# A change to a kernel

A Trainium2 kernel in raw Bass. Each change is traced through the code before it is run; then its result is given, and at the end why.

## The inputs

From the reference program:

~~~python
kernel_name = 'mk_decoder_preln_d1_seqx_r4_d31f13'
~~~

The reference program's inputs, by name, type and shape:

~~~text
x: float32 [4, 512, 256]
ctx_1024: float32 [4, 1024, 256]
L0_attn_Wq: float32 [256, 1024]
L0_attn_bq: float32 [1024]
L0_attn_Wkv: float32 [256, 256]
L0_attn_bkv: float32 [256]
L0_attn_Wo: float32 [1024, 256]
L0_xattn_norm_w: float32 [256]
L0_xattn_norm_b: float32 [256]
L0_xattn_norm1_w: float32 [256]
L0_xattn_norm1_b: float32 [256]
L0_xattn_Wq: float32 [256, 256]
L0_xattn_bq: float32 [256]
L0_xattn_Wk: float32 [256, 256]
L0_xattn_bk: float32 [256]
L0_xattn_Wv: float32 [256, 256]
L0_xattn_bv: float32 [256]
L0_xattn_Wo: float32 [256, 256]
L0_xattn_bo: float32 [256]
L0_ffn_w_router: float32 [256, 64]
L0_ffn_b_router: float32 [64]
L0_ffn_we_gate: float32 [64, 256, 128]
L0_ffn_we_up: float32 [64, 256, 128]
L0_ffn_we_down: float32 [64, 128, 256]
L0_ffn_ws_gate: float32 [256, 128]
L0_ffn_ws_up: float32 [256, 128]
L0_ffn_ws_down: float32 [128, 256]
~~~

## The kernel

This version passes the check below. Parts that the changes do not touch are left out, as marked.

~~~python
import concourse.bass as bass
from concourse import mybir
from contextlib import ExitStack
F32 = mybir.dt.float32
F32R = mybir.dt.float32r
BF16 = mybir.dt.bfloat16
I32 = mybir.dt.int32
U32 = mybir.dt.uint32
ALU = mybir.AluOpType
ACT = mybir.ActivationFunctionType
AX = mybir.AxisListType
P = 128
B, T, D = 4, 512, 256
NT, DC = T // P, D // P
H, HD = 8, 128
S, XH, XE = 1024, 16, 16
SC = S // P
HG, NG = 4, 4
W = P // HG
E, F, K = 64, 128, 8
GR = 8
EPS = 1e-5
SELF_SCALE = float(HD) ** -0.5
CROSS_SCALE = float(XE) ** -0.5
ROUTED = 2.5
NEG = -1e30
REGION = B * T + P
TILES = B * T * K // P + E
P_AT = [P * i * (i + 1) // 2 for i in range(NT)]
PT_AT = [0, 512, 896, 1152]
TRI = P * NT * (NT + 1) // 2
BANK = 512
NORMS = 5
BLOCKS = 4
RING = 4
SLOTS = 4
AHEAD = 7
FIELDS = 4
ROWS_IN = E * REGION + P
ROWS_OUT = TILES * P
FFN_LOADS = 5
CROSS_LOADS = 8 + 2 * DC + 3 * HG
FIRST_MAX_UNIT = 4
HALF = K // 2
N_CONST = 8
class Signal:
    def __init__(self, sem, per_batch, step=1):
        self.sem, self.per_batch, self.step = sem, per_batch, step
    def value(self, b, k):
        return b * (self.per_batch * self.step) + k * self.step
def build(nc, a, out):
    ctx = ExitStack()
    with ctx:
        def sb(name, shape, dt=F32):
            return ctx.enter_context(nc.sbuf_tensor(name, shape, dt))
        def sem(name):
            return ctx.enter_context(nc.semaphore(name))
        def signal(name, per_batch, step=1):
            return Signal(sem(name), per_batch, step)
        X = sb("residual", [P, B * NT, D])
# ... lines 61 to 78 left out
        C = sb("context", [P, SC, D])
# ... lines 80 to 96 left out
        VX = sb("cross_v", [P, SC, XH, XE + 1])
# ... lines 98 to 103 left out
        KS = [sb(f"k_stack{i}", [P, HG, S], F32R) for i in range(2)]
        QS = [sb(f"q_stack{i}", [P, HG, T], F32R) for i in range(2)]
        MP = sb("max_halves", [P, 2, NT, HG])
        MX = sb("max_columns", [P, NT, HG, W])
        PX = [sb(f"cross_probs{i}", [P, 2, T]) for i in range(2)]
        q_whole = sb("q_whole", [P, T])
        QR = [sb(f"q_rows{i}", [P, XE, W]) for i in range(2)]
        OR = sb("out_rows", [P, XE, W])
        RG = sb("cross_row_inv", [P, XE])
        xn = sb("normed", [P, NT, D])
        xnT = sb("normed_t", [P, DC, T])
        QT = [sb(f"q_t{i}", [P, T]) for i in range(2)]
        KT = sb("k_t", [P, T])
        V = sb("v", [P, NT, HD])
        PR = [sb(f"probs{i}", [P, TRI]) for i in range(2)]
        PT = sb("probs_t", [P, TRI])
        wide = sb("wide", [P, H * T])
        OT = wide[:].rearrange("p (h t) -> p h t", h=H)
        CT = wide[:, 0:DC * S].rearrange("p (c s) -> p c s", c=DC)
        O = wide[:, DC * S:DC * S + NT * D].rearrange("p (i d) -> p i d", i=NT)
# ... lines 124 to 135 left out
        region1 = sb("region1", [P, E])
# ... lines 137 to 139 left out
        def in_probs(which, n, inner):
            return PR[which][:, n * NT * E:(n + 1) * NT * E].rearrange(inner, i=NT, g=GR)
        SCR = in_probs(0, 0, "p (i g e) -> p i (g e)")
        SWB = in_probs(0, 1, "p (i g e) -> p i (g e)")
        SRT = in_probs(0, 2, "p (i g e) -> p i g e")
        CMP = in_probs(0, 3, "p (i g e) -> p i g e")
        CMQ = in_probs(0, 4, "p (i g e) -> p i g e")
        SEL = in_probs(1, 0, "p (i g e) -> p i (g e)")
        GS = sb("group_scores", [P, NT, GR])
        TOP = sb("top_scores", [P, NT, K])
        SEL16 = sb("selected16", [P, NT, E], BF16)
        WSUM = sb("weight_sum", [P, NT])
        CNT = sb("expert_counts", [P, E])
        def beside(col, n):
            return PR[1][:, NT * E + col:NT * E + col + n]
        BASE = beside(7 * E, E)
        V8 = sb("slots_sorted", [P, NT, K])
        IDXB = sb("batch_slots", [P, NT, K], U32)
        SLOT1 = sb("token_slots_1", [P, B * NT, K])
        IDX = sb("token_results", [P, B * NT, K], U32)
        WTS = sb("token_weights", [P, B * NT, K])
        ZERO = beside(8 * E, D)
        TF = beside(2 * E, E)
        TI = beside(3 * E, E).bitcast(I32)
        CUM = beside(4 * E, E)
        NEED = beside(5 * E, E).bitcast(I32)
        DD = BASE
        COUNT_I = beside(6 * E, E).bitcast(I32)
        IND = beside(0, 2 * E).rearrange("p (h e) -> p h e", h=2)
        TE = sb("tile_expert", [P, 2])
        TX = sb("tile_excess", [P, 2])
        TBF = sb("tile_fields_f", [P, 2, FIELDS])
        TB = sb("tile_fields", [P, 2, FIELDS], I32)
        TROW = PT[0:1, 0:2 * P * FIELDS].bitcast(I32)
        w_ring = wide[:, 0:RING * 3 * D].rearrange("p (s n) -> p s n", s=RING)
        SG = [wide[:, 3072 + i * F:3072 + (i + 1) * F] for i in range(2)]
        HH = [wide[:, 3328 + i * F:3328 + (i + 1) * F] for i in range(2)]
        HT = [wide[:, 3584 + i * P:3584 + (i + 1) * P] for i in range(2)]
        XS = [PX[0][:].rearrange("p a t -> p (a t)")[:, i * D:(i + 1) * D] for i in range(SLOTS)]
        XT = [PX[1][:].rearrange("p a t -> p (a t)")[:, i * D:(i + 1) * D] for i in range(SLOTS)]
        OS = [QR[i // 2][:].rearrange("p m w -> p (m w)")[:, (i % 2) * D:(i % 2 + 1) * D] for i in range(SLOTS)]
        G = [C[:, j, :] for j in range(K)]
        EQ = QR[0][:].rearrange("p m w -> p (m w)").rearrange("p (j e) -> p j e", e=E)
        s_gate = q_whole[:]
        s_hid = OR[:].rearrange("p m w -> p (m w)")
        rows_in = nc.dram_tensor("rows_in", (ROWS_IN, D), F32, kind="Internal").ap()
        rows_out = nc.dram_tensor("rows_out", (ROWS_OUT, D), F32, kind="Internal").ap()
        table = nc.dram_tensor("tile_rows", (2 * P, FIELDS), I32, kind="Internal").ap()
        PS = ctx.enter_context(nc.psum_tensor("psum", [P, 8 * BANK], F32))
        def bank(n, lo=0, hi=BANK):
            return PS[:, n * BANK + lo:n * BANK + hi]
        S_PS = [bank(3, 384, 512), bank(4, 0, 256), bank(3, 0, 384), bank(2)]
        T_PS = [bank(5), bank(6, 0, 384), bank(1, 0, 256), bank(6, 384, 512)]
# ... lines 193 to 253 left out
        s_zero = sem("zero_rows_ready")
# ... lines 255 to 262 left out
        s_ix = signal("slots_ready", 1)
        s_scat = signal("rows_scattered", NT * K, 16)
        e_ld = [sem(f"tile_loaded{i}") for i in range(SLOTS)]
        e_st = [sem(f"tile_stored{i}") for i in range(SLOTS)]
        e_T = sem("tile_transposed")
        e_XT = sem("tile_t_ready")
        e_GU = sem("gate_up_ready")
        e_SG = sem("silu_ready")
        e_H = sem("hidden_ready")
        e_HP = sem("hidden_transposed")
        e_HT = sem("hidden_t_ready")
        e_D = sem("down_ready")
        e_O = sem("tile_out_ready")
        w_dma = [sem(f"weights_landing{i}") for i in range(2)]
        w_ready = sem("weights_ready")
        s_tab = sem("table_made")
        s_tabc = sem("table_step")
        s_idx = sem("result_row_step")
        s_tabd = sem("table_stored")
        s_tabl = sem("table_loaded")
        s_tabn = sem("table_zero_tile")
# ... lines 284 to 288 left out
        def _(sp):
# ... lines 290 to 293 left out
            sp.dma_start(peT[:], a["position_t"]).then_inc(ld_small, 16)
            sp.dma_start(bq[:], a["L0_attn_bq"].rearrange("(h p) -> p h", p=P), allow_slow_non_contiguous=True).then_inc(ld_small, 16)
            sp.dma_start(bkv[:], a["L0_attn_bkv"].rearrange("(h p) -> p h", p=P), allow_slow_non_contiguous=True).then_inc(ld_small, 16)
            sp.dma_start(wo[:], a["L0_attn_Wo"].rearrange("(h p) n -> p h n", p=P)).then_inc(ld_wo, 16)
            for i in range(1, B):
                sp.dma_start(X[:, i * NT:(i + 1) * NT, :], xv[i]).then_inc(ld_x[i], 16)
            def stack(b, g):
                sp.wait_ge(s_lo.sem, s_lo.value(b, 3 * g + 3))
                for j in range(HG):
                    done = s_stack[g % 2][j].sem
                    for t, (kp, qp) in enumerate(((k_hi, q_hi), (k_lo, q_hi), (k_hi, q_lo), (k_lo, q_lo))):
                        rows, head = slice(W * t, W * t + W), slice(W * j, W * j + W)
                        sp.dma_start(KS[g % 2][rows, j, :].bitcast(F32), kp[head, :].bitcast(F32)).then_inc(done, 16)
                        sp.dma_start(QS[g % 2][rows, j, :].bitcast(F32), qp[head, :].bitcast(F32)).then_inc(done, 16)
            def stack_max(b, g):
                sp.wait_ge(s_mh.sem, s_mh.value(b, g + 1))
                for j in range(HG):
                    sp.dma_start(QS[g % 2][XE:XE + 1, j, :].bitcast(F32),
                                 m_hi[W * j + XE:W * j + XE + 1, :].bitcast(F32)).then_inc(s_aug.sem, 16)
                sp.wait_ge(s_ml.sem, s_ml.value(b, g + 1))
                for j in range(HG):
                    sp.dma_start(QS[g % 2][2 * W + XE:2 * W + XE + 1, j, :].bitcast(F32),
                                 m_lo[W * j + XE:W * j + XE + 1, :].bitcast(F32)).then_inc(s_aug.sem, 16)
# ... lines 317 to 329 left out
            for j in range(HG):
                for b_g, v in ((bq_g, a["L0_xattn_bq"]), (bk_g, a["L0_xattn_bk"])):
                    sp.dma_start(b_g[W * j:W * j + XE, :], v.rearrange("(g j e) -> j e g", j=HG, e=XE)[j],
                                 allow_slow_non_contiguous=True).then_inc(ld_cross, 16)
                sp.dma_start(bk_g[W * j + XE:W * j + XE + 1, :], ones4[j:j + 1, :]).then_inc(ld_cross, 16)
            sp.dma_start(wr[:], a["L0_ffn_w_router"].rearrange("(c p) n -> p c n", p=P)).then_inc(ld_ffn, 16)
# ... lines 336 to 339 left out
            with sp.Fori(0, B) as b:
                stack(b, 0)
                for g in range(NG):
                    stack_max(b, g)
                    if g + 1 < NG:
                        stack(b, g + 1)
            sp.wait_ge(s_tab, 1)
            sp.dma_start(table.rearrange("(h p) f -> p h f", h=2), TB[:]).then_inc(s_tabd, 16)
            sp.wait_ge(s_tabd, 16)
            sp.dma_start(TROW, table.rearrange("(o t) f -> o (t f)", o=1)).then_inc(s_tabl, 16)
            sp.wait_ge(s_tabl, 16)
            sp.dma_start(rows_in[E * REGION:ROWS_IN, :], ZERO).then_inc(s_zero, 16)
            sp.wait_ge(s_zero, 16)
            sp.wait_ge(s_scat.sem, s_scat.value(B, 1))
            def field(t, f, top):
                return sp.value_load(TROW[0:1, bass.ds(t * FIELDS + f, 1)], min_val=0, max_val=top)
            def load_tile(t, slot, freed):
                row = field(t, 0, E * REGION)
                expert = field(t, 3, E)
                if freed is not None:
                    sp.wait_ge(e_T, freed)
                sp.wait_ge(w_ready, expert)
                sp.dma_start(XS[slot], rows_in[bass.ds(row, P), :]).then_inc(e_ld[slot], 16)
            def store_tile(t, slot):
                sp.wait_ge(e_O, t + 3)
                sp.dma_start(rows_out[bass.ds(t * P, P), :], OS[slot]).then_inc(e_st[slot], 16)
            for t in range(AHEAD):
                load_tile(t, t % SLOTS, t - SLOTS + 1 if t >= SLOTS else None)
            with sp.Fori(0, TILES // SLOTS) as n:
                for u in range(SLOTS):
                    load_tile(n * SLOTS + u + AHEAD, (u + AHEAD) % SLOTS, n * SLOTS + u + AHEAD - SLOTS + 1)
                    store_tile(n * SLOTS + u, u)
            ov = out.rearrange("b (i p) d -> (b i) p d", p=P)
            with sp.Fori(0, B * NT) as t:
                sp.wait_ge(s_fin, t + 1)
# ... lines 375 to 377 left out
        def _(pool):
# ... lines 379 to 387 left out
            nc.gpsimd.memset(MX[:], 0.0).then_inc(s_vones, 1)
            pool.wait_ge(s_const0, 2)
            nc.gpsimd.affine_select(out=ident[:], in_=ident[:], compare_op=ALU.not_equal, fill=1.0,
                                    base=0, pattern=[[-1, P]], channel_multiplier=1).then_inc(s_const, 1)
# ... lines 392 to 395 left out
            nc.gpsimd.memset(before16[:], 1.0).then_inc(s_const0, 1)
            nc.gpsimd.iota(region_i, pattern=[[REGION, E]], base=1, channel_multiplier=0).then_inc(s_const0, 1)
            nc.gpsimd.iota(tile_i[:], pattern=[[P, 2]], base=0, channel_multiplier=1).then_inc(s_const0, 1)
            pool.wait_ge(s_const, 3)
            nc.gpsimd.tensor_copy(ident16[:], ident[:]).then_inc(s_const, 1)
            pool.wait_ge(s_const0, 6)
            nc.gpsimd.affine_select(out=lower8[:], in_=lower8[:], compare_op=ALU.is_gt, fill=0.0,
                                    base=0, pattern=[[1, GR], [-1, GR]], channel_multiplier=0).then_inc(s_const, 1)
            nc.gpsimd.affine_select(out=before16[:], in_=before16[:], compare_op=ALU.is_gt, fill=0.0,
                                    base=0, pattern=[[1, P]], channel_multiplier=-1).then_inc(s_const, 1)
            nc.gpsimd.tensor_copy(region1[:], region_i).then_inc(s_const, 1)
            nc.gpsimd.tensor_copy(tile_no[:], tile_i[:]).then_inc(s_const0, 1)
            nc.gpsimd.memset(CNT[:], 0.0).then_inc(s_const0, 1)
            pool.dma_start(table[0:P, 0:2], tile_i[:]).then_inc(s_scat.sem, 16)
            with pool.Fori(0, B) as b:
                pool.wait_ge(s_var.sem, s_var.value(b, 1))
                nc.gpsimd.tensor_tensor(rstd[:, 0:NT], vep[:, 0:NT], mhalf[:, 0:NT], ALU.pow).then_inc(s_rstd.sem, 1)
                pool.wait_ge(s_cvar.sem, s_cvar.value(b, 1))
                nc.gpsimd.tensor_tensor(c_rstd[:], c_vep[:], mhalf[:], ALU.pow).then_inc(s_crstd.sem, 1)
                pool.wait_ge(s_crstd.sem, s_crstd.value(b, 1))
                nc.gpsimd.tensor_tensor(pool_scratch[:], mhalf[:, 0:1], mhalf[:, 0:1], ALU.mult)
                for i in range(SC):
# ... lines 418 to 420 left out
                for n in range(1, NORMS):
                    pool.wait_ge(s_var.sem, s_var.value(b, n + 1))
                    nc.gpsimd.tensor_tensor(rstd[:, 0:NT], vep[:, 0:NT], mhalf[:, 0:NT], ALU.pow).then_inc(s_rstd.sem, 1)
                pool.wait_ge(s_ix.sem, s_ix.value(b, 1))
                nc.gpsimd.tensor_tensor(pool_scratch2[:], mhalf[:, 0:1], mhalf[:, 0:1], ALU.mult)
                for i in range(NT):
                    for j in range(K):
                        nc.gpsimd.indirect_dma_start(
                            out=rows_in, out_offset=bass.IndirectOffsetOnAxis(ap=IDXB[:, i, j:j + 1], axis=0),
                            in_=xr[:, i, :], in_offset=None).then_inc(s_scat.sem, 16)
            gate, up, down = a["L0_ffn_we_gate"], a["L0_ffn_we_up"], a["L0_ffn_we_down"]
            pool.wait_ge(s_tab, 1)
            pool.wait_ge(s_scat.sem, s_scat.value(B, 1))
            def load_expert(e, slot, parity):
                w = w_ring[:, slot, 0:4 * F].rearrange("p (c n) -> p c n", c=DC)
                last_row = pool.value_load(COUNT_I[0:1, bass.ds(e, 1)], min_val=0, max_val=B * T)
                pool.dma_start(w[:, :, 0:F], gate[e].rearrange("(c p) n -> p c n", p=P)).then_inc(w_dma[parity], 16)
                pool.dma_start(w[:, :, F:2 * F], up[e].rearrange("(c p) n -> p c n", p=P)).then_inc(w_dma[parity], 16)
                pool.dma_start(w_ring[:, slot, 4 * F:4 * F + D], down[e]).then_inc(w_dma[parity], 16)
                pool.dma_start(rows_in[bass.ds(e * REGION + last_row, P), :], ZERO).then_inc(w_dma[parity], 16)
            def landed(parity, value):
                pool.wait_ge(w_dma[parity], value)
                nc.gpsimd.sem_inc(w_ready, 1)
            for e in range(RING):
                load_expert(e, e, e % 2)
                if e:
                    landed((e - 1) % 2, 64 * ((e - 1) // 2 + 1))
            with pool.Fori(1, E // RING) as n:
                for u in range(RING):
                    need = pool.value_load(NEED[0:1, bass.ds(n * RING + u - RING, 1)], min_val=1, max_val=TILES + 1)
                    pool.wait_ge(e_D, need)
                    load_expert(n * RING + u, u, u % 2)
                    landed((u + 1) % 2, n * (64 * RING // 2) + 64 * ((u + 1) // 2))
            landed((E - 1) % 2, 64 * E // 2)
            for i in range(SLOTS):
                pool.wait_ge(e_st[i], 16 * (TILES // SLOTS + 1))
            nc.gpsimd.sem_inc(g_use, K)
            pool.wait_ge(s_idx, 4 * B * NT)
            with pool.Fori(0, B) as n:
                pool.wait_ge(g_use, n * (NT * K) + K)
                nc.gpsimd.tensor_copy(IDXB[:].rearrange("p i j -> p (i j)"),
                                      IDX[:, bass.ds(n * NT, NT), :].rearrange("p i j -> p (i j)")).then_inc(s_tabn, 1)
                pool.wait_ge(s_tabn, n + 1)
                for i in range(NT):
                    for j in range(K):
                        if j % HALF == 0:
                            at = 2 * i + j // HALF
                            pool.wait_ge(g_use, n * (NT * K) + i * K + j + HALF)
                            nc.gpsimd.tensor_tensor(carry[:, at:at + 1], mhalf[:, 0:1], mhalf[:, 0:1], ALU.mult)
                        nc.gpsimd.indirect_dma_start(
                            out=G[j], out_offset=None, in_=rows_out,
                            in_offset=bass.IndirectOffsetOnAxis(ap=IDXB[:, i, j:j + 1], axis=0)).then_inc(g_ld[j], 16)
        @block.scalar
        def _(act):
            act.wait_ge(ld_small, 48)
            act.wait_ge(ld_cross, CROSS_LOADS * 16)
            context = a["ctx_1024"].rearrange("b (i p) d -> b p i d", p=P)
            with act.Fori(0, B) as b:
                act.wait_ge(s_batch, b + 1)
                act.dma_start(C[:], context[b]).then_inc(ld_ctx.sem, 16)
                act.wait_ge(s_kv.sem, s_kv.value(b, 1))
                nc.scalar.copy(V[:].rearrange("p i d -> p (i d)"), bank(1)).then_inc(s_kva.sem, 1)
                def probs_t(h):
                    act.wait_ge(s_t.sem, s_t.value(b, h + 1))
                    if h:
                        act.wait_ge(s_pv.sem, s_pv.value(b, h))
                    for j in (1, 2, 3):
                        n = T - P * j
                        last = nc.scalar.copy(PT[:, PT_AT[j]:PT_AT[j] + n], T_PS[j])
                    last.then_inc(s_pta.sem, 1)
                def attn_t(h):
                    act.wait_ge(s_pv.sem, s_pv.value(b, h + 1))
                    nc.scalar.activation(OT[:, h, :], bank(7), ACT.Identity, bias=bkv[:, 1:2]).then_inc(s_oe.sem, 1)
# ... lines 494 to 514 left out
                def high_parts(g):
# ... lines 516 to 519 left out
                    for half in range(2):
                        act.wait_ge(s_pk[half].sem, s_pk[half].value(b, g + 1))
                        nc.scalar.activation(k_hi[:, half * T:(half + 1) * T], bank(half), ACT.Identity,
                                             bias=bk_g[:, g:g + 1]).then_inc(s_hi.sem, 1)
                    act.wait_ge(s_pq.sem, s_pq.value(b, g + 1))
                    nc.scalar.activation(q_hi[:], bank(7), ACT.Identity, bias=bq_g[:, g:g + 1]).then_inc(s_hi.sem, 1)
                    if g:
                        act.wait_ge(s_qr.sem, s_qr.value(b, g))
                    nc.scalar.activation(q_whole[:], bank(7), ACT.Identity, bias=bq_g[:, g:g + 1]).then_inc(s_qw.sem, 1)
                def max_high(g):
                    act.wait_ge(s_mT.sem, s_mT.value(b, g + 1))
                    if g:
                        act.wait_ge(s_aug.sem, s_aug.value(b, g))
                    nc.scalar.mul(m_hi[:], bank(2), -1.0).then_inc(s_mh.sem, 1)
                act.wait_ge(s_scat.sem, s_scat.value(b, 1))
                high_parts(0)
                for g in range(NG):
# ... lines 537 to 539 left out
                    for u in range(SC * 2):
                        n = g * SC * 2 + u
                        act.wait_ge(s_st.sem, s_st.value(b, n + 1))
                        if n >= 2:
                            act.wait_ge(s_pvx.sem, s_pvx.value(b, n - 1))
                        pair = PS[:, (2 + 2 * (u % 2)) * BANK:(4 + 2 * (u % 2)) * BANK]
                        nc.scalar.activation(PX[u % 2][:].rearrange("p j l -> p (j l)"), pair, ACT.Exp,
                                             scale=CROSS_SCALE).then_inc(s_ex.sem, 1)
                act.wait_ge(s_lg.sem, s_lg.value(b, 1))
                nc.scalar.activation(SCR.rearrange("p i e -> p (i e)"), bank(0, 0, NT * E), ACT.Exp,
                                     scale=-1.0).then_inc(s_ez.sem, 1)
                act.wait_ge(s_gu.sem, s_gu.value(b, 1))
                nc.scalar.activation(s_gate, bank(2), ACT.Silu).then_inc(s_sg.sem, 1)
            for i in range(SLOTS):
                nc.scalar.sem_inc(e_st[i], 16)
            nc.scalar.sem_inc(e_O, 2)
            with act.Fori(0, TILES // SLOTS) as n:
                for u in range(SLOTS):
                    t = n * SLOTS + u
                    act.wait_ge(e_GU, t + 1)
                    nc.scalar.activation(SG[u % 2], bank(2 + u % 2, 0, F), ACT.Silu).then_inc(e_SG, 1)
                    act.wait_ge(e_HP, t + 1)
                    nc.scalar.copy(HT[u % 2], bank(4 + u % 2, 0, P)).then_inc(e_HT, 1)
                    act.wait_ge(e_D, t + 2)
                    act.wait_ge(e_st[u], n * 16 + 16)
                    nc.scalar.copy(OS[u], bank(6 + u % 2, 0, D)).then_inc(e_O, 1)
        @block.vector
        def _(dve):
            dve.wait_ge(s_const, N_CONST)
            dve.wait_ge(ld_small, 48)
# ... lines 570 to 576 left out
            with dve.Fori(0, B) as b:
                n_links = [0]
                def link(ins):
                    n_links[0] += 1
                    ins.then_inc(s_dve.sem, 1)
                def linked():
                    dve.wait_ge(s_dve.sem, s_dve.value(b, n_links[0]))
                def settle():
                    linked()
                    link(nc.vector.memset(scratch[:], 0.0))
# ... lines 587 to 601 left out
                def x_row(i):
                    return X[:, b * NT + i, :]
                def xn_row(i):
                    return xn[:, i, :]
# ... lines 606 to 618 left out
                def q_t(h):
                    dve.wait_ge(s_q.sem, s_q.value(b, h + 1))
                    if h >= 2:
                        dve.wait_ge(s_s.sem, s_s.value(b, h - 1))
                    nc.vector.scalar_tensor_tensor(QT[h % 2][:], bank(0), bq[:, h:h + 1], peT[:],
                                                   ALU.add, ALU.add).then_inc(s_qe.sem, 1)
                def probs_t(h):
                    dve.wait_ge(s_t.sem, s_t.value(b, h + 1))
                    if h:
                        dve.wait_ge(s_pv.sem, s_pv.value(b, h))
                    nc.vector.tensor_copy(PT[:, 0:T], T_PS[0]).then_inc(s_ptd.sem, 1)
# ... lines 630 to 657 left out
                def affine(first, w, bias):
                    for c in range(DC):
                        last = nc.vector.tensor_scalar(xnT[:, c, :], bank(first + c), w[:, c:c + 1], bias[:, c:c + 1],
                                                       ALU.mult, ALU.add)
                    last.then_inc(s_xnTe.sem, 1)
# ... lines 663 to 671 left out
                def low_parts(g):
                    for half in range(2):
                        dve.wait_ge(s_hi.sem, s_hi.value(b, 3 * g + half + 1))
                        cols = slice(half * T, (half + 1) * T)
                        nc.vector.scalar_tensor_tensor(k_lo[:, cols], bank(half), bk_g[:, g:g + 1],
                                                       k_hi[:, cols].bitcast(F32), ALU.add, ALU.subtract).then_inc(s_lo.sem, 1)
                    dve.wait_ge(s_qw.sem, s_qw.value(b, g + 1))
                    nc.vector.tensor_tensor(q_lo[:], q_whole[:], q_hi[:].bitcast(F32), ALU.subtract).then_inc(s_lo.sem, 1)
                    if g >= 2:
                        dve.wait_ge(s_o.sem, s_o.value(b, g - 1))
                    nc.vector.transpose(QR[g % 2][:], q_whole[:].rearrange("p (q m) -> p m q", m=XE)).then_inc(s_qr.sem, 1)
                def maxima(g, n):
                    j, i, half = n // (2 * NT), n // 2 % NT, n % 2
                    k = g * 2 * NT * HG + n
                    dve.wait_ge(s_p1.sem, s_p1.value(b, k + 1))
                    nc.vector.tensor_reduce(MP[:, half, i, j:j + 1], bank(k % 2), AX.X, ALU.max).then_inc(s_p1d.sem, 1)
                def max_columns(g):
                    dve.wait_ge(s_p1d.sem, s_p1d.value(b, (g + 1) * 2 * NT * HG))
                    if g:
                        dve.wait_ge(s_mT.sem, s_mT.value(b, g))
                    nc.vector.tensor_tensor(MX[:, :, :, XE], MP[:, 0], MP[:, 1], ALU.max).then_inc(s_mx.sem, 1)
                def max_low(g):
                    dve.wait_ge(s_mh.sem, s_mh.value(b, g + 1))
                    nc.vector.scalar_tensor_tensor(m_lo[:], bank(2), -1.0, m_hi[:].bitcast(F32),
                                                   ALU.mult, ALU.subtract).then_inc(s_ml.sem, 1)
                def out_rows(g):
                    dve.wait_ge(s_pvx.sem, s_pvx.value(b, (g + 1) * SC * 2))
                    nc.vector.transpose(OR[:], bank(6).rearrange("p (q m) -> p m q", m=XE)).then_inc(s_or.sem, 1)
                    dve.wait_ge(s_or.sem, s_or.value(b, g + 1))
                    link(nc.vector.reciprocal(RG[:], OR[:, :, XE]))
                    linked()
                    mine = O[:, g, :].rearrange("p (m e) -> p m e", e=XE)
                    link(nc.vector.tensor_tensor(mine, OR[:, :, 0:XE],
                                                 RG[:].unsqueeze(2).to_broadcast([P, XE, XE]), ALU.mult))
                    linked()
                    nc.vector.tensor_tensor(mine, mine, QR[g % 2][:, :, 0:XE], ALU.add).then_inc(s_o.sem, 1)
# ... lines 708 to 740 left out
                def each(ap):
                    return ap.rearrange("p i e -> p (i e)")
                def over_tiles(row):
                    return row.unsqueeze(1).to_broadcast([P, NT, E])
# ... lines 745 to 802 left out
                for i in range(NT):
                    link(nc.vector.max(V8[:, i, :], SWB[:, i, :]))
                linked()
                link(nc.vector.tensor_copy(SLOT1[:, bass.ds(b * NT, NT), :], V8[:]))
                nc.vector.tensor_scalar(IDXB[:], V8[:], -1.0, None, ALU.add).then_inc(s_ix.sem, 1)
                for i in range(NT):
                    linked()
# ... lines 810 to 815 left out
                dve.wait_ge(s_sg.sem, s_sg.value(b, 1))
                nc.vector.tensor_tensor(s_hid, s_gate, bank(3), ALU.mult).then_inc(s_sh.sem, 1)
                dve.wait_ge(s_sd.sem, s_sd.value(b, 1))
                for i in range(NT):
# ... lines 820 to 824 left out
            steps = [0]
            def then(ins):
                ins.then_inc(s_tabc, 1)
                steps[0] += 1
                dve.wait_ge(s_tabc, steps[0])
            then(nc.vector.tensor_scalar(TI, CNT[:], float(P - 1), None, ALU.add))
            then(nc.vector.tensor_scalar(TI, TI, 7, None, ALU.logical_shift_right))
            then(nc.vector.tensor_copy(TF, TI))
            then(nc.vector.memset(ZERO, 0.0))
            then(nc.vector.memset(IND[:, 0, :], 1.0))
            then(nc.vector.tensor_tensor_scan(CUM, IND[:, 0, :], TF, 0.0, ALU.mult, ALU.add))
            then(nc.vector.tensor_scalar(NEED, CUM, 1.0, None, ALU.add))
            then(nc.vector.tensor_copy(COUNT_I, CNT[:]))
# ... lines 838 to 850 left out
            then(nc.vector.tensor_copy(TB[:], TBF[:]))
            then(nc.vector.tensor_scalar(TB[:, :, 2], TB[:, :, 2], RING - 1, None, ALU.bitwise_and))
            nc.vector.sem_inc(s_tab, 1)
            with dve.Fori(0, B * NT) as t:
                nc.vector.tensor_tensor(EQ, SLOT1[:, t, :].unsqueeze(2).to_broadcast([P, K, E]),
                                        region1[:].unsqueeze(1).to_broadcast([P, K, E]), ALU.is_ge).then_inc(s_idx, 1)
                dve.wait_ge(s_idx, t * 4 + 1)
                nc.vector.tensor_tensor(EQ, EQ, DD.unsqueeze(1).to_broadcast([P, K, E]), ALU.mult).then_inc(s_idx, 1)
                dve.wait_ge(s_idx, t * 4 + 2)
                nc.vector.tensor_reduce(V8[:, 0, :], EQ, AX.X, ALU.add).then_inc(s_idx, 1)
                dve.wait_ge(s_idx, t * 4 + 3)
                nc.vector.scalar_tensor_tensor(IDX[:, t, :], SLOT1[:, t, :], -1.0, V8[:, 0, :], ALU.add, ALU.add).then_inc(s_idx, 1)
                dve.wait_ge(s_idx, t * 4 + 4)
            def tile_t(t, u):
                dve.wait_ge(e_T, t + 1)
                nc.vector.tensor_copy(XT[u % SLOTS], bank(u % 2, 0, D)).then_inc(e_XT, 1)
            nc.vector.sem_inc(e_H, 1)
            for t in range(3):
                tile_t(t, t)
            with dve.Fori(0, TILES // SLOTS) as n:
                for u in range(SLOTS):
                    t = n * SLOTS + u
                    dve.wait_ge(e_SG, t + 1)
                    nc.vector.tensor_tensor(HH[u % 2], SG[u % 2], bank(2 + u % 2, F, 2 * F), ALU.mult).then_inc(e_H, 1)
                    tile_t(t + 3, u + 3)
            with dve.Fori(0, B * NT) as t:
                for j in range(K):
                    dve.wait_ge(g_ld[j], t * 16 + 16)
                    dve.wait_ge(g_use, t * K + K + j)
                    last = nc.vector.scalar_tensor_tensor(X[:, t, :], G[j], WTS[:, t, j:j + 1], X[:, t, :],
                                                          ALU.mult, ALU.add).then_inc(g_use, 1)
                dve.wait_ge(g_use, t * K + 2 * K)
                nc.vector.sem_inc(s_fin, 1)
# ... lines 884 to 891 left out
                def transpose_rows(src, tiles, first_bank):
                    for c in range(DC):
                        for i in range(tiles):
                            at = (first_bank + c * (tiles // NT)) * BANK + i * P
                            last = nc.tensor.transpose(PS[:, at:at + P], src[:, i, c * P:(c + 1) * P], ident[:])
                    return last
# ... lines 898 to 907 left out
                def q_proj(h):
                    if h:
                        pe.wait_ge(s_qe.sem, s_qe.value(b, h))
                    for c in range(DC):
                        last = nc.tensor.matmul(bank(0), wq[:, c, h * HD:(h + 1) * HD], xnT[:, c, :],
                                                start=(c == 0), stop=(c == DC - 1))
                    last.then_inc(s_q.sem, 1)
                def scores(h):
                    pe.wait_ge(s_qe.sem, s_qe.value(b, h + 1))
                    if h == 0:
                        pe.wait_ge(s_kvd.sem, s_kvd.value(b, 1))
                    else:
                        pe.wait_ge(s_exp.sem, s_exp.value(b, h))
                    for i in range(NT):
                        nc.tensor.matmul(S_PS[i], QT[h % 2][:, i * P:(i + 1) * P], KT[:, 0:P * (i + 1)],
                                         start=True, stop=False)
                        last = nc.tensor.matmul(S_PS[i][:, P * i:P * (i + 1)], ident16[:], causal16[:],
                                                start=False, stop=True)
                    last.then_inc(s_s.sem, 1)
                def transposes(h):
                    pe.wait_ge(s_norm.sem, s_norm.value(b, h + 1))
                    if h:
                        pe.wait_ge(s_ptd.sem, s_ptd.value(b, h))
                        pe.wait_ge(s_pta.sem, s_pta.value(b, h))
                    else:
                        pe.wait_ge(s_kva.sem, s_kva.value(b, 1))
                    for j in range(NT):
                        for i in range(j, NT):
                            last = nc.tensor.transpose(T_PS[j][:, P * (i - j):P * (i - j + 1)],
                                                       PR[h % 2][:, P_AT[i] + P * j:P_AT[i] + P * (j + 1)], ident[:])
                    last.then_inc(s_t.sem, 1)
                def attn(h):
                    pe.wait_ge(s_ptd.sem, s_ptd.value(b, h + 1))
                    pe.wait_ge(s_pta.sem, s_pta.value(b, h + 1))
                    if h:
                        pe.wait_ge(s_oe.sem, s_oe.value(b, h))
                    for j in range(NT):
                        last = nc.tensor.matmul(bank(7, P * j), V[:, j, :], PT[:, PT_AT[j]:PT_AT[j] + T - P * j],
                                                start=(j == 0), stop=(j == NT - 1))
                    last.then_inc(s_pv.sem, 1)
# ... lines 948 to 976 left out
                def project(g):
                    for half in range(2):
                        for c in range(DC):
                            last = nc.tensor.matmul(bank(half), wk_g[:, c, g, :], CT[:, c, half * T:(half + 1) * T],
                                                    start=(c == 0), stop=(c == DC - 1))
                        last.then_inc(s_pk[half].sem, 1)
                    for c in range(DC):
                        last = nc.tensor.matmul(bank(7), wq_g[:, c, g, :], xnT[:, c, :],
                                                start=(c == 0), stop=(c == DC - 1))
                    last.then_inc(s_pq.sem, 1)
                def max_scores(g, n):
                    j, i, half = n // (2 * NT), n // 2 % NT, n % 2
                    k = g * 2 * NT * HG + n
                    if n % (2 * NT) == 0:
                        st = s_stack[g % 2][j]
                        pe.wait_ge(st.sem, st.value(b, g // 2 + 1))
                    if n < 2:
                        pe.wait_ge(s_lo.sem, s_lo.value(b, 3 * min(g + 1, NG) if g else 3))
                    if k >= 2:
                        pe.wait_ge(s_p1d.sem, s_p1d.value(b, k - 1))
                    nc.tensor.matmul(bank(k % 2), QS[g % 2][:, j, i * P:(i + 1) * P],
                                     KS[g % 2][:, j, half * T:(half + 1) * T], start=True, stop=True).then_inc(s_p1.sem, 1)
                def gap(g):
                    pe.wait_ge(s_mx.sem, s_mx.value(b, g + 1))
                    if g:
                        pe.wait_ge(s_ex.sem, s_ex.value(b, g * 2 * SC))
                    for i in range(NT):
                        last = nc.tensor.transpose(bank(2, i * P, i * P + P), MX[:, i].rearrange("p j w -> p (j w)"), ident[:])
                    last.then_inc(s_mT.sem, 1)
                    if g + 1 < NG:
                        if g:
                            pe.wait_ge(s_lo.sem, s_lo.value(b, 3 * g + 3))
                        pe.wait_ge(s_qr.sem, s_qr.value(b, g + 1))
                        project(g + 1)
                def cross_scores(g, u):
                    c, n = u // 2, g * 2 * SC + u
                    if u < 2:
                        pe.wait_ge(s_ml.sem, s_ml.value(b, g + 1))
                        pe.wait_ge(s_aug.sem, s_aug.value(b, g + 1))
                    else:
                        pe.wait_ge(s_ex.sem, s_ex.value(b, n - 1))
                    for jj in range(2):
                        j = 2 * (u % 2) + jj
                        last = nc.tensor.matmul(bank(2 + 2 * (u % 2) + jj), KS[g % 2][:, j, c * P:(c + 1) * P],
                                                QS[g % 2][:, j, :], start=True, stop=True)
                    last.then_inc(s_st.sem, 1)
                def cross_pv(g, u):
                    c, n = u // 2, g * 2 * SC + u
                    pe.wait_ge(s_ex.sem, s_ex.value(b, n + 1))
                    if u < 2 and g:
                        pe.wait_ge(s_or.sem, s_or.value(b, g))
                    for jj in range(2):
                        j = 2 * (u % 2) + jj
                        last = nc.tensor.matmul(PS[W * j:W * j + XE + 1, 6 * BANK:7 * BANK], VX[:, c, HG * g + j, :],
                                                PX[u % 2][:, jj, :], start=(c == 0), stop=(c == SC - 1))
                    last.then_inc(s_pvx.sem, 1)
# ... lines 1033 to 1089 left out
            def transposes_of(slot, bank_no, loaded, freed):
                pe.wait_ge(e_ld[slot], loaded)
                if freed is not None:
                    pe.wait_ge(e_XT, freed)
                for c in range(DC):
                    last = nc.tensor.transpose(bank(bank_no, c * P, (c + 1) * P), XS[slot][:, c * P:(c + 1) * P], ident[:])
                last.then_inc(e_T, 1)
            def ring_slot(t):
                return pe.value_load(TROW[0:1, bass.ds(t * FIELDS + 2, 1)], min_val=0, max_val=RING - 1)
            def gate_up(t, u, freed):
                slot = ring_slot(t)
                pe.wait_ge(e_XT, t + 1)
                if freed is not None:
                    pe.wait_ge(e_H, freed)
                for c in range(DC):
                    last = nc.tensor.matmul(bank(2 + u % 2, 0, 2 * F), XT[u % SLOTS][:, c * P:(c + 1) * P],
                                            w_ring[:, bass.ds(slot, 1), c * 2 * F:(c + 1) * 2 * F].squeeze(1),
                                            start=(c == 0), stop=(c == DC - 1))
                last.then_inc(e_GU, 1)
# ... lines 1109 to 1123 left out
NAMES = ['x', 'ctx_1024', 'L0_attn_Wq', 'L0_attn_bq', 'L0_attn_Wkv', 'L0_attn_bkv', 'L0_attn_Wo',
# ... lines 1125 to 1128 left out
def kernel(**inputs):
# ... lines 1130 to 1140 left out
    aps = {n: nc.dram_tensor("in_" + n, v.shape, F32, kind="ExternalInput").ap() for n, v in arrays.items()}
    out = nc.dram_tensor("out", (B, T, D), F32, kind="ExternalOutput").ap()
# ... lines 1143 to 1146 left out
~~~

## The check

Each version is built for the chip and then run in the instruction-level simulator with its race detector on. The run must end, and the outputs must be finite and agree with the reference within bounds. A version can fail by a data race, a semaphore race, a deadlock, NaN or inf, wrong values, a read of memory that it has not written, or a refusal by the build. The simulator fills memory that was never written with NaN and refuses most reads of bytes that still belong to an earlier tile.

## Change 1, to the kernel above

~~~diff
--- before.py
+++ after.py
@@ -41,6 +41,8 @@
 FFN_LOADS = 5
 CROSS_LOADS = 8 + 2 * DC + 3 * HG
 FIRST_MAX_UNIT = 4
+PARTS = TILES // (4 * B * 4)
+PK = -(-K // PARTS)
 HALF = K // 2
 N_CONST = 8
 class Signal:
@@ -155,10 +157,11 @@
         BASE = beside(7 * E, E)
         V8 = sb("slots_sorted", [P, NT, K])
         IDXB = sb("batch_slots", [P, NT, K], U32)
-        SLOT1 = sb("token_slots_1", [P, B * NT, K])
-        IDX = sb("token_results", [P, B * NT, K], U32)
+        SLOT1 = sb("token_slots_1", [P, B * NT, PARTS * PK])
+        IDX = sb("token_results", [P, B * NT, PARTS * PK], U32)
         WTS = sb("token_weights", [P, B * NT, K])
         ZERO = beside(8 * E, D)
+        MOVE = beside(8 * E + D, PK * E).rearrange("p (j e) -> p j e", e=E)
         TF = beside(2 * E, E)
         TI = beside(3 * E, E).bitcast(I32)
         CUM = beside(4 * E, E)
@@ -178,6 +181,7 @@
         XS = [PX[0][:].rearrange("p a t -> p (a t)")[:, i * D:(i + 1) * D] for i in range(SLOTS)]
         XT = [PX[1][:].rearrange("p a t -> p (a t)")[:, i * D:(i + 1) * D] for i in range(SLOTS)]
         OS = [QR[i // 2][:].rearrange("p m w -> p (m w)")[:, (i % 2) * D:(i % 2 + 1) * D] for i in range(SLOTS)]
+        OS2 = [QR[i][:].rearrange("p m w -> p (m w)").rearrange("p (i d) -> p i d", d=D) for i in range(2)]
         G = [C[:, j, :] for j in range(K)]
         EQ = QR[0][:].rearrange("p m w -> p (m w)").rearrange("p (j e) -> p j e", e=E)
         s_gate = q_whole[:]
@@ -263,7 +267,7 @@
         s_ix = signal("slots_ready", 1)
         s_scat = signal("rows_scattered", NT * K, 16)
         e_ld = [sem(f"tile_loaded{i}") for i in range(SLOTS)]
-        e_st = [sem(f"tile_stored{i}") for i in range(SLOTS)]
+        e_st = [sem(f"tiles_stored{i}") for i in range(2)]
         e_T = sem("tile_transposed")
         e_XT = sem("tile_t_ready")
         e_GU = sem("gate_up_ready")
@@ -349,26 +353,29 @@
             sp.dma_start(TROW, table.rearrange("(o t) f -> o (t f)", o=1)).then_inc(s_tabl, 16)
             sp.wait_ge(s_tabl, 16)
             sp.dma_start(rows_in[E * REGION:ROWS_IN, :], ZERO).then_inc(s_zero, 16)
-            sp.wait_ge(s_zero, 16)
             sp.wait_ge(s_scat.sem, s_scat.value(B, 1))
-            def field(t, f, top):
-                return sp.value_load(TROW[0:1, bass.ds(t * FIELDS + f, 1)], min_val=0, max_val=top)
-            def load_tile(t, slot, freed):
-                row = field(t, 0, E * REGION)
-                expert = field(t, 3, E)
-                if freed is not None:
-                    sp.wait_ge(e_T, freed)
-                sp.wait_ge(w_ready, expert)
-                sp.dma_start(XS[slot], rows_in[bass.ds(row, P), :]).then_inc(e_ld[slot], 16)
-            def store_tile(t, slot):
-                sp.wait_ge(e_O, t + 3)
-                sp.dma_start(rows_out[bass.ds(t * P, P), :], OS[slot]).then_inc(e_st[slot], 16)
-            for t in range(AHEAD):
-                load_tile(t, t % SLOTS, t - SLOTS + 1 if t >= SLOTS else None)
-            with sp.Fori(0, TILES // SLOTS) as n:
-                for u in range(SLOTS):
-                    load_tile(n * SLOTS + u + AHEAD, (u + AHEAD) % SLOTS, n * SLOTS + u + AHEAD - SLOTS + 1)
-                    store_tile(n * SLOTS + u, u)
+            gate, up, down = a["L0_ffn_we_gate"], a["L0_ffn_we_up"], a["L0_ffn_we_down"]
+            def load_expert(e, slot, parity):
+                w = w_ring[:, slot, 0:4 * F].rearrange("p (c n) -> p c n", c=DC)
+                last_row = sp.value_load(COUNT_I[0:1, bass.ds(e, 1)], min_val=0, max_val=B * T)
+                sp.dma_start(w[:, :, 0:F], gate[e].rearrange("(c p) n -> p c n", p=P)).then_inc(w_dma[parity], 16)
+                sp.dma_start(w[:, :, F:2 * F], up[e].rearrange("(c p) n -> p c n", p=P)).then_inc(w_dma[parity], 16)
+                sp.dma_start(w_ring[:, slot, 4 * F:4 * F + D], down[e]).then_inc(w_dma[parity], 16)
+                sp.dma_start(rows_in[bass.ds(e * REGION + last_row, P), :], ZERO).then_inc(w_dma[parity], 16)
+            def landed(parity, value):
+                sp.wait_ge(w_dma[parity], value)
+                nc.sync.sem_inc(w_ready, 1)
+            for e in range(RING):
+                load_expert(e, e, e % 2)
+                if e:
+                    landed((e - 1) % 2, 64 * ((e - 1) // 2 + 1))
+            with sp.Fori(1, E // RING) as n:
+                for u in range(RING):
+                    need = sp.value_load(NEED[0:1, bass.ds(n * RING + u - RING, 1)], min_val=1, max_val=TILES + 1)
+                    sp.wait_ge(e_D, need)
+                    load_expert(n * RING + u, u, u % 2)
+                    landed((u + 1) % 2, n * (64 * RING // 2) + 64 * ((u + 1) // 2))
+            landed((E - 1) % 2, 64 * E // 2)
             ov = out.rearrange("b (i p) d -> (b i) p d", p=P)
             with sp.Fori(0, B * NT) as t:
                 sp.wait_ge(s_fin, t + 1)
@@ -428,38 +435,33 @@
                         nc.gpsimd.indirect_dma_start(
                             out=rows_in, out_offset=bass.IndirectOffsetOnAxis(ap=IDXB[:, i, j:j + 1], axis=0),
                             in_=xr[:, i, :], in_offset=None).then_inc(s_scat.sem, 16)
-            gate, up, down = a["L0_ffn_we_gate"], a["L0_ffn_we_up"], a["L0_ffn_we_down"]
-            pool.wait_ge(s_tab, 1)
-            pool.wait_ge(s_scat.sem, s_scat.value(B, 1))
-            def load_expert(e, slot, parity):
-                w = w_ring[:, slot, 0:4 * F].rearrange("p (c n) -> p c n", c=DC)
-                last_row = pool.value_load(COUNT_I[0:1, bass.ds(e, 1)], min_val=0, max_val=B * T)
-                pool.dma_start(w[:, :, 0:F], gate[e].rearrange("(c p) n -> p c n", p=P)).then_inc(w_dma[parity], 16)
-                pool.dma_start(w[:, :, F:2 * F], up[e].rearrange("(c p) n -> p c n", p=P)).then_inc(w_dma[parity], 16)
-                pool.dma_start(w_ring[:, slot, 4 * F:4 * F + D], down[e]).then_inc(w_dma[parity], 16)
-                pool.dma_start(rows_in[bass.ds(e * REGION + last_row, P), :], ZERO).then_inc(w_dma[parity], 16)
-            def landed(parity, value):
-                pool.wait_ge(w_dma[parity], value)
-                nc.gpsimd.sem_inc(w_ready, 1)
-            for e in range(RING):
-                load_expert(e, e, e % 2)
-                if e:
-                    landed((e - 1) % 2, 64 * ((e - 1) // 2 + 1))
-            with pool.Fori(1, E // RING) as n:
-                for u in range(RING):
-                    need = pool.value_load(NEED[0:1, bass.ds(n * RING + u - RING, 1)], min_val=1, max_val=TILES + 1)
-                    pool.wait_ge(e_D, need)
-                    load_expert(n * RING + u, u, u % 2)
-                    landed((u + 1) % 2, n * (64 * RING // 2) + 64 * ((u + 1) // 2))
-            landed((E - 1) % 2, 64 * E // 2)
-            for i in range(SLOTS):
-                pool.wait_ge(e_st[i], 16 * (TILES // SLOTS + 1))
+            pool.wait_ge(s_tabl, 16)
+            pool.wait_ge(s_zero, 16)
+            def load_tile(t, slot, freed):
+                row = pool.value_load(TROW[0:1, bass.ds(t * FIELDS, 1)], min_val=0, max_val=E * REGION)
+                expert = pool.value_load(TROW[0:1, bass.ds(t * FIELDS + 3, 1)], min_val=0, max_val=E)
+                if freed is not None:
+                    pool.wait_ge(e_T, freed)
+                pool.wait_ge(w_ready, expert)
+                pool.dma_start(XS[slot], rows_in[bass.ds(row, P), :]).then_inc(e_ld[slot], 16)
+            def store_tiles(t, pair):
+                pool.wait_ge(e_O, t + 1 + 3)
+                pool.dma_start(rows_out[bass.ds(t * P, 2 * P), :].rearrange("(i p) d -> p i d", p=P),
+                               OS2[pair]).then_inc(e_st[pair], 16)
+            for t in range(AHEAD):
+                load_tile(t, t % SLOTS, t - SLOTS + 1 if t >= SLOTS else None)
+            with pool.Fori(0, TILES // SLOTS) as n:
+                for u in range(SLOTS):
+                    load_tile(n * SLOTS + u + AHEAD, (u + AHEAD) % SLOTS, n * SLOTS + u + AHEAD - SLOTS + 1)
+                    if u % 2:
+                        store_tiles(n * SLOTS + u - 1, u // 2)
+            for i in range(2):
+                pool.wait_ge(e_st[i], 16 * (TILES // SLOTS))
             nc.gpsimd.sem_inc(g_use, K)
-            pool.wait_ge(s_idx, 4 * B * NT)
+            pool.wait_ge(s_idx, 4 * B * NT * PARTS)
             with pool.Fori(0, B) as n:
                 pool.wait_ge(g_use, n * (NT * K) + K)
-                nc.gpsimd.tensor_copy(IDXB[:].rearrange("p i j -> p (i j)"),
-                                      IDX[:, bass.ds(n * NT, NT), :].rearrange("p i j -> p (i j)")).then_inc(s_tabn, 1)
+                nc.gpsimd.tensor_copy(IDXB[:], IDX[:, bass.ds(n * NT, NT), 0:K]).then_inc(s_tabn, 1)
                 pool.wait_ge(s_tabn, n + 1)
                 for i in range(NT):
                     for j in range(K):
@@ -550,10 +552,8 @@
                                      scale=-1.0).then_inc(s_ez.sem, 1)
                 act.wait_ge(s_gu.sem, s_gu.value(b, 1))
                 nc.scalar.activation(s_gate, bank(2), ACT.Silu).then_inc(s_sg.sem, 1)
-            for i in range(SLOTS):
-                nc.scalar.sem_inc(e_st[i], 16)
             nc.scalar.sem_inc(e_O, 2)
-            with act.Fori(0, TILES // SLOTS) as n:
+            def act_tiles(n, first):
                 for u in range(SLOTS):
                     t = n * SLOTS + u
                     act.wait_ge(e_GU, t + 1)
@@ -561,8 +561,12 @@
                     act.wait_ge(e_HP, t + 1)
                     nc.scalar.copy(HT[u % 2], bank(4 + u % 2, 0, P)).then_inc(e_HT, 1)
                     act.wait_ge(e_D, t + 2)
-                    act.wait_ge(e_st[u], n * 16 + 16)
+                    if u % 2 == 0 and not first:
+                        act.wait_ge(e_st[u // 2], n * 16)
                     nc.scalar.copy(OS[u], bank(6 + u % 2, 0, D)).then_inc(e_O, 1)
+            act_tiles(0, True)
+            with act.Fori(1, TILES // SLOTS) as n:
+                act_tiles(n, False)
         @block.vector
         def _(dve):
             dve.wait_ge(s_const, N_CONST)
@@ -803,7 +807,7 @@
                 for i in range(NT):
                     link(nc.vector.max(V8[:, i, :], SWB[:, i, :]))
                 linked()
-                link(nc.vector.tensor_copy(SLOT1[:, bass.ds(b * NT, NT), :], V8[:]))
+                link(nc.vector.tensor_copy(SLOT1[:, bass.ds(b * NT, NT), 0:K], V8[:]))
                 nc.vector.tensor_scalar(IDXB[:], V8[:], -1.0, None, ALU.add).then_inc(s_ix.sem, 1)
                 for i in range(NT):
                     linked()
@@ -831,6 +835,7 @@
             then(nc.vector.tensor_scalar(TI, TI, 7, None, ALU.logical_shift_right))
             then(nc.vector.tensor_copy(TF, TI))
             then(nc.vector.memset(ZERO, 0.0))
+            then(nc.vector.memset(SLOT1[:, :, K:PARTS * PK], 1.0))
             then(nc.vector.memset(IND[:, 0, :], 1.0))
             then(nc.vector.tensor_tensor_scan(CUM, IND[:, 0, :], TF, 0.0, ALU.mult, ALU.add))
             then(nc.vector.tensor_scalar(NEED, CUM, 1.0, None, ALU.add))
@@ -851,28 +856,34 @@
             then(nc.vector.tensor_copy(TB[:], TBF[:]))
             then(nc.vector.tensor_scalar(TB[:, :, 2], TB[:, :, 2], RING - 1, None, ALU.bitwise_and))
             nc.vector.sem_inc(s_tab, 1)
-            with dve.Fori(0, B * NT) as t:
-                nc.vector.tensor_tensor(EQ, SLOT1[:, t, :].unsqueeze(2).to_broadcast([P, K, E]),
-                                        region1[:].unsqueeze(1).to_broadcast([P, K, E]), ALU.is_ge).then_inc(s_idx, 1)
-                dve.wait_ge(s_idx, t * 4 + 1)
-                nc.vector.tensor_tensor(EQ, EQ, DD.unsqueeze(1).to_broadcast([P, K, E]), ALU.mult).then_inc(s_idx, 1)
-                dve.wait_ge(s_idx, t * 4 + 2)
-                nc.vector.tensor_reduce(V8[:, 0, :], EQ, AX.X, ALU.add).then_inc(s_idx, 1)
-                dve.wait_ge(s_idx, t * 4 + 3)
-                nc.vector.scalar_tensor_tensor(IDX[:, t, :], SLOT1[:, t, :], -1.0, V8[:, 0, :], ALU.add, ALU.add).then_inc(s_idx, 1)
-                dve.wait_ge(s_idx, t * 4 + 4)
             def tile_t(t, u):
                 dve.wait_ge(e_T, t + 1)
                 nc.vector.tensor_copy(XT[u % SLOTS], bank(u % 2, 0, D)).then_inc(e_XT, 1)
             nc.vector.sem_inc(e_H, 1)
             for t in range(3):
                 tile_t(t, t)
-            with dve.Fori(0, TILES // SLOTS) as n:
-                for u in range(SLOTS):
-                    t = n * SLOTS + u
-                    dve.wait_ge(e_SG, t + 1)
-                    nc.vector.tensor_tensor(HH[u % 2], SG[u % 2], bank(2 + u % 2, F, 2 * F), ALU.mult).then_inc(e_H, 1)
-                    tile_t(t + 3, u + 3)
+            def dve_tile(t, u):
+                dve.wait_ge(e_SG, t + 1)
+                nc.vector.tensor_tensor(HH[u % 2], SG[u % 2], bank(2 + u % 2, F, 2 * F), ALU.mult).then_inc(e_H, 1)
+                tile_t(t + 3, u + 3)
+            for part in range(PARTS):
+                cols = slice(part * PK, part * PK + PK)
+                with dve.Fori(0, B * NT) as m:
+                    t, step = m * SLOTS + part * B * NT * SLOTS, m * 4 + part * B * NT * 4
+                    dve_tile(t, 0)
+                    nc.vector.tensor_tensor(MOVE, SLOT1[:, m, cols].unsqueeze(2).to_broadcast([P, PK, E]),
+                                            region1[:].unsqueeze(1).to_broadcast([P, PK, E]), ALU.is_ge).then_inc(s_idx, 1)
+                    dve_tile(t + 1, 1)
+                    dve.wait_ge(s_idx, step + 1)
+                    nc.vector.tensor_tensor(MOVE, MOVE, DD.unsqueeze(1).to_broadcast([P, PK, E]), ALU.mult).then_inc(s_idx, 1)
+                    dve_tile(t + 2, 2)
+                    dve.wait_ge(s_idx, step + 2)
+                    nc.vector.tensor_reduce(V8[:, 0, 0:PK], MOVE, AX.X, ALU.add).then_inc(s_idx, 1)
+                    dve_tile(t + 3, 3)
+                    dve.wait_ge(s_idx, step + 3)
+                    nc.vector.scalar_tensor_tensor(IDX[:, m, cols], SLOT1[:, m, cols], -1.0, V8[:, 0, 0:PK],
+                                                   ALU.add, ALU.add).then_inc(s_idx, 1)
+                    dve.wait_ge(s_idx, step + 4)
             with dve.Fori(0, B * NT) as t:
                 for j in range(K):
                     dve.wait_ge(g_ld[j], t * 16 + 16)
~~~

### Trace

1. The diff in order.
- Constants: PARTS = TILES // (4·B·4), PK = ceil(K/PARTS).
- SLOT1 and IDX widen to PARTS·PK columns. MOVE is a new view in PR[1]. OS2 pairs the OS slots. e_st shrinks to two semaphores.
- SP drops its s_zero wait and the tile loads and stores, and takes over load_expert and landed (w_ring, w_dma, w_ready, COUNT_I, NEED, ZERO).
- Pool waits s_tabl and s_zero, then loads tiles, stores pairs, waits e_st and s_idx, and copies IDX columns 0:K.
- ACT drops the e_st presets, peels trip 0 and waits e_st on even u only.
- DVE writes SLOT1 columns 0:K, memsets the rest, and spreads the index work over the tile loop through MOVE.

2. Numbers. TILES = 4·512·8/128 + 64 = 192. PARTS = 192/64 = 3, PK = 3, so there are 9 columns. The index loop makes 3 · 16 trips of 4 tiles, which is 192. SLOT1 and IDX grow by 64 bytes per partition each, a small growth.

3. MOVE. It starts at 256 + 8·64 + 256 = 1024 and is 192 long, ending at 1216; TRI is 1280. ZERO is 768..1024, DD 704..768, COUNT_I 640..704, NEED 576..640. MOVE meets none of them, and the SEL area is 0..256. Attention users of PR[1] belong to the batch loop, and DVE reaches this code after it. MOVE also leaves QR[0], so OS copies by ACT during the loop do not strike the index work.

4. Unwritten column. SLOT1 column 8 is written by `memset(SLOT1[:, :, K:PARTS * PK], 1.0)`, inside `then`, before part 2 reads cols 6:9. Its IDX result lands in column 8, and Pool copies only `0:K`. Columns 0..7 come from the batch loop. No NaN follows.

5. DVE hazards in the index work. The DRAIN does not make a same-engine read after write safe, as the Trainium skill's VectorE page states, so each pair needs its wait. For part 1, m = 2: step = 8 + 64 = 72. The first op brings s_idx to 73 and the multiply waits 73. The reduce waits 74, the IDX op waits 75, and the trip ends waiting 76. The next trip rewrites MOVE only after that. The last is m = 15, part 2: step = 188, ending at 192. Pool waits 4·16·3 = 192. The counts agree.

6. DVE tile indices. For part 0, m = 0, tiles 0..3 use u 0..3. The final trip has t = 60 + 128 = 188, tiles 188..191, and tile_t up to 194, the same as in the old loop. HH, SG and bank parities match since t is a multiple of 4.

7. Stores. OS[0], OS[1] are QR[0] halves 0:256 and 256:512; OS2[0] views the same bytes as [P, 2, 256]. Rows t·P to t·P + 255 as `(i p) d -> p i d` put tile t+i at i. The e_O preset is 2, so tile t copied gives t+3, and the wait `t + 1 + 3` covers tile t+1. The last store is tiles 190 and 191, rows up to 24576 = ROWS_OUT.

8. e_st. Each pair receives 16 per trip. At n = 1, u = 0, ACT waits e_st[0] ≥ 16, the store of tiles 0 and 1. u = 1 needs no own wait, because the same DMA covered both halves. At n = 47 it waits 752. Pool finally waits 16·48 = 768, the true total. Two stores of one pair are never in flight together, since the second needs e_O from copies that waited on the first.

9. Do Pool's loads read rows_in before the scatter has landed? Pool waits only s_tabl and s_zero directly. Each load waits `w_ready` ≥ expert, and w_ready rises on SP after `sp.wait_ge(s_scat.sem, ...)` and after that expert's four DMAs, tail zero rows included. Excess tiles presumably read the E·REGION rows, covered by s_zero; the lines filling the table are left out. The same chain orders the scatter's reads of IDXB before its rewrite. XS over PX[0] follows s_tab through s_tabl.

10. SP's weight loads. COUNT_I and NEED are complete before s_tab, which SP awaited. w_ring over wide likewise. Expert e+2 shares parity with e and is issued after landed(e), so each 64-step total is unambiguous. At n = 1, u = 0: landed(1, 128 + 0), which is experts 1 and 3. The final wait is 64·32. Plain copies without cast are legal from SP, and sem_inc takes the form the other engines use. The last zero write ends at most at 64·REGION, clear of the s_zero rows.

11. Can the two queues deadlock? Store of (t, t+1), t even, is now issued after load t+8. That load waits w_ready for its expert e, and landed(e) comes after load_expert(e+1), which waits until e−3 is done. ACT copy of tile t+4 needs that store, and ACT's HT copy for t+5 lies behind it. So the cycle closes if the last tile of e−3 is t+5 or later.

12. With two tiles per expert and t+8 the first of e, e−1 holds t+6 and t+7, e−2 holds t+4 and t+5, and e−3 ends at t+3. Down(t+3) needs no later store, so it proceeds. A cycle needs experts e−1 and e−2 to hold at most two tiles together, with matching parity. The mean load is 16384/64 = 256 rows, two or three tiles. The old order closed at at most one tile in the pair, so the margin is thinner by one tile and rests on the routing of the data.

13. The transposes: load 8 waits e_T ≥ 5, tile 4 transposed, which needs no store. DVE's index waits are on its own finished ops, so they add no cross-engine cycle. At the end, excess tiles need at most w_ready = 64, which landed(E−1) supplies without a further load.

14. Final gather: Pool waits both e_st totals and s_idx before copying IDX and gathering rows_out. g_use thresholds are unchanged.

15. Weighing: no certain fault was found. The one possible failure is the hang of step 11, needing two adjacent experts with about half the mean load. The riskiest new access is Pool reading rows_in, closed by `pool.wait_ge(w_ready, expert)` after SP's s_scat wait. The forecast is a pass.

Verdict before the run: it passes the check (chance of passing: 82 in 100).

### Result

The version deadlocked.

~~~text
DeadlockException: Deadlock detected!
simulate(): machine quiescent with 11 timeline(s) still parked — deadlock:
  Core 0: SP waits for PE, PE waits for DVE, DVE waits for ACT, ACT waits for PL, PL waits for SP.
  The program has branches, so an instruction said to be still to come may never run.
  Core 0: SP is stuck at I-5556 (FusedRegOps, just before kernel.py:360): down_ready (Sem196) is 70 and must be >= 71. PE I-5326 (Matmult, kernel.py:1132) adds 1 on each pass of its loop, and PE is stuck in that loop at I-5338; 3 more instructions would add to it.
  Core 0: PE is stuck at I-5338 (Matmult, kernel.py:1127): hidden_ready (Sem193) is 70 and must be >= 71. DVE I-3402 (TensorTensor, kernel.py:867) adds 1 on each pass of its loop, and DVE is stuck in that loop at I-3419; 7 more instructions would add to it.
  Core 0: DVE is stuck at I-3419 (TensorTensor, kernel.py:867): silu_ready (Sem192) is 69 and must be >=
~~~

## Trying a fix

Step 11 found this cycle with t = 64. SP needs `down_ready` 71, tile 69; PE lacks `hidden_ready` 71 and DVE another `silu_ready` beyond 69. ACT likely awaits the store of tiles 64 and 65, queued behind load 72. Storing before that load breaks it.

~~~diff
--- before.py
+++ after.py
@@ -453,7 +453,7 @@
             with pool.Fori(0, TILES // SLOTS) as n:
                 for u in range(SLOTS):
-                    load_tile(n * SLOTS + u + AHEAD, (u + AHEAD) % SLOTS, n * SLOTS + u + AHEAD - SLOTS + 1)
                     if u % 2:
                         store_tiles(n * SLOTS + u - 1, u // 2)
+                    load_tile(n * SLOTS + u + AHEAD, (u + AHEAD) % SLOTS, n * SLOTS + u + AHEAD - SLOTS + 1)
             for i in range(2):
                 pool.wait_ge(e_st[i], 16 * (TILES // SLOTS))
~~~

The store of tiles t and t+1 now follows load t+7 and precedes load t+8. A cycle through ACT then needs experts e-1 and e-2 to hold one tile together, as in the old order. Load t+8 gains a wait for the copy of tile t+1, which needs only loads already issued. Counts and addresses stay the same. A later fault hidden by the hang, such as a race in the moved DMAs, remains the main risk. Chance of passing: 88 in 100.

The patched version passed the check.

The run passed, which bears out step 11's ring; the patched version was not run on a chip. The swap cures the fault for this routing and keeps the paired stores. It gives up issuing load t+8 before the store's `e_O` wait. As in the kernel before the change, a ring remains if two neighbouring experts hold at most one tile together. The order of `load_expert` and `landed` on SP is the other place to mend.

## Why change 1 failed

The rule comes from the code: an in-order queue must not hold an announcement behind a wait that needs that announcement to be met. Before the change, the store of tile t followed load t+7, and two tiles in experts e-1 and e-2 together kept the ring open. In the change the store of tiles t and t+1, t even, follows load t+8, so where that load is the first of expert e, three are needed. A chip would hang too; the Trainium skill's page on debugging hangs names unsatisfiable semaphore waits.

The trace in hindsight. Step 12 went wrong. Step 11 had found the ring, and step 12 its condition: "experts e−1 and e−2 to hold at most two tiles together". It was then set aside with "The mean load is 16384/64 = 256 rows", an average used as if it bounded each expert. Nothing printed balances the routing: the code takes `min_val=0, max_val=B * T` for a count, and `TILES = B * T * K // P + E` allows for uneven experts. Two neighbours of at most 128 rows each are enough, where an even t matches.

The comparison with the old order was right: there the ring closed only where the pair held at most one tile. Step 15 should have ranked the lost tile as the likely failure. The patched version restores that tile by moving the store alone, and its run passed.

To carry over. When stores are paired or loads and stores change queues around a weight ring, write the smallest tile counts per expert that keep the wait cycle open, and test them against the smallest counts the code admits, not the mean.
